# A change to a kernel

A Trainium2 kernel in raw Bass. Each change is traced through the code before it is run; then its result is given, and at the end why.

## The inputs

From the reference program:

~~~python
kernel_name = 'mk_xattn_ffn_d1_seqx_r4_6466b8'
~~~

The reference program's inputs, by name, type and shape:

~~~text
x: float32 [16, 128, 512]
ctx_2048: float32 [16, 128, 512]
L0_xattn_Wq: float32 [512, 512]
L0_xattn_Wk: float32 [128, 512]
L0_xattn_Wv: float32 [128, 512]
L0_xattn_Wfc: float32 [512, 512]
L0_xattn_bfc: float32 [512]
L0_ffn_w_gating: float32 [2, 512, 2048]
L0_ffn_w_linear: float32 [2048, 512]
~~~

## The kernel

This version passes the check below. Parts that the changes do not touch are left out, as marked.

~~~python
from contextlib import ExitStack
import concourse.bass as bass
from concourse import mybir
F32 = mybir.dt.float32
F32R = mybir.dt.float32r
F16 = mybir.dt.float16
BF16 = mybir.dt.bfloat16
FP8 = mybir.dt.float8e4
ALU = mybir.AluOpType
ACT = mybir.ActivationFunctionType
AX_X = mybir.AxisListType.X
AX_XY = mybir.AxisListType.XY
P = 128
D = 512
KT = D // P
BATCHES = 16
SEQ = 128
NB = 4
TOK = NB * SEQ
BLOCKS = BATCHES // NB
HEADS, GROUPS, HD = 32, 8, 16
HPG = HEADS // GROUPS
PAIRS = GROUPS // 2
HIDDEN = 2048
HT = HIDDEN // P
# ... lines 26 to 28 left out
TILES = NB * GROUPS
LAG = 3
PBUF = LAG + 1
VPARTS = 3
VW = VPARTS * HD + 1
UHEADS = 2 * HPG
USES = HEADS // UHEADS
CHUNK = 1024
MAX_ROWS = 4
SROWS = 96
W_KV, W_Q, W_FC, W_GATE, W_LIN = 0, 1, 3, 5, 5 + HT
CHUNKS = W_LIN + HT // 2
# ... lines 41 to 44 left out
W_SLOTS = 15
W_LAG = 4
W_BEFORE_MOVES = [(W_PLACES, 9), (9, 12), (12, W_SLOTS)]
W_AT_QUERY = [(5, 7), (7, 8), (8, 9), (9, 12)]
# ... lines 49 to 66 stand in the diff
        def sb(name, shape, dt):
            return ctx.enter_context(nc.sbuf_tensor(name, shape, dt))
        def shared(first, second):
            with ExitStack() as inner:
                a = [inner.enter_context(nc.sbuf_tensor(*s)) for s in first]
# ... lines 72 to 75 left out
        wk = sb("wk", [P, 2, KT, P], F32R)
        wv = sb("wv", [P, KT, 2, P], F32R)
        wq = sb("wq", [P, 2, KT, D], F32R)
        wfc = sb("wfc", [P, 2, KT, D], F32R)
        wgate8 = sb("wgate8", [P, HT, KT, 2, P], FP8)
        wlin8 = sb("wlin8", [P, HT, D], FP8)
        bias = sb("bias", [P, D], F32)
        ident = sb("ident", [P, P], F32)
# ... lines 84 to 86 left out
        stage2 = sb("stage2", [P, CHUNK], F32)
        xin = sb("xin", [P, NB, D], F32)
        x1 = sb("x1", [P, NB, D], F32)
        xn2 = sb("xn2", [P, D], F32)
        cin, khl = shared([("cin", [P, KT, TOK], F32)], [("khl", [P, 2, 2, TOK], F32R)])
        cq = sb("cq", [P, 2, KT, TOK], F32R)
        xT, p32, phi, plo = shared(
            [("xT", [P, 2, KT, TOK], F32R)],
            [("p32", [P, PBUF, TOK], F32), ("phi", [P, PBUF, TOK], F16), ("plo", [P, PBUF, TOK], F16)])
        parity = sb("parity", [P, 2], F32)
        spare = sb("spare", [P, 1], F32)
        xn, qs = shared([("xn", [P, NB, D], F32)], [("qs", [P, PAIRS, HPG, TOK], F32R)])
        ks = sb("ks", [P, PAIRS, 2, TOK], F32R)
        vt = sb("vt", [P, NB, GROUPS, VW], BF16)
# ... lines 101 to 107 stand in the diff
        orec = sb("orec", [P, 2, UHEADS], F32)
        ao = sb("ao", [P, D], F32)
        stage3, aoT = shared([("stage3", [P, CHUNK], F32)], [("aoT", [P, 2, KT, P], F32R)])
        x2T = sb("x2T", [P, KT, TOK], FP8)
        y = sb("y", [P, D], BF16)
        bn1 = sb("bn1", [P, NB, 6], F32)
        mv1 = sb("mv1", [P, NB, 2], F32)
        var1 = sb("var1", [P, NB], F32)
        rstd1 = sb("rstd1", [P, NB], F32)
        bn2 = sb("bn2", [P, 6], F32)
        mv2 = sb("mv2", [P, 2], F32)
        var2 = sb("var2", [P, 1], F32)
# ... lines 120 to 127 stand in the diff
        w_in = [sem(f"w_in{i}") for i in range(W_PLACES)]
        b_in = sem("b_in")
        k_stacked = sem("k_stacked")
        q_stacked = [sem(f"q_stacked{p}") for p in range(PAIRS)]
# ... lines 132 to 142 left out
        xT_done, xT_hi, xT_lo = sem("xT_done"), sem("xT_hi"), sem("xT_lo")
        k_done, k_hi, k_lo = sem("k_done"), sem("k_hi"), sem("k_lo")
# ... lines 145 to 148 left out
        s_done, max_ok, mhi_ok, mneg_ok, mT_done, mrow_ok = (
            sem("s_done"), sem("max_ok"), sem("mhi_ok"), sem("mneg_ok"), sem("mT_done"), sem("mrow_ok"))
        st_done, p32_ok, phi_ok, plo_ok = sem("st_done"), sem("p32_ok"), sem("phi_ok"), sem("plo_ok")
        pv_done, osum_ok, orec_ok, ao_ok = sem("pv_done"), sem("osum_ok"), sem("orec_ok"), sem("ao_ok")
        aoT_done, aoT_hi, aoT_lo, fc_done = sem("aoT_done"), sem("aoT_hi"), sem("aoT_lo"), sem("fc_done")
        x1_ok, stat2, mv2_ok, var2_ok, rstd2_ok, xn2_ok, x2T_done, x2T_ok = (
            sem("x1_ok"), sem("stat2"), sem("mv2_ok"), sem("var2_ok"), sem("rstd2_ok"), sem("xn2_ok"),
            sem("x2T_done"), sem("x2T_ok"))
# ... lines 157 to 159 left out
        lin_done, y_ok, out_ok = sem("lin_done"), sem("y_ok"), sem("out_ok")
        def tok(b):
            return slice(b * SEQ, (b + 1) * SEQ)
        def place_of(c):
            return c % W_PLACES if c < W_SLOTS else W_PLACES_LATE[c % len(W_PLACES_LATE)]
        def slot_chunk(n):
            c = W_SLOTS + n // 2
# ... lines 167 to 172 left out
                return x1[:, 2 * p - 4:2 * p - 2, :].rearrange("p b n -> p (b n)")
            return stage2[:, :] if p == 4 else stage3[:, :]
        def chunk_in(c):
# ... lines 176 to 183 stand in the diff
            def load_chunk(c):
                before = [e for e in range(c) if place_of(e) == place_of(c)]
                if before:
                    sp.wait_ge(w_used, before[-1] + 1)
                sp.dma_start(chunk_place(c), w_d[c]).then_inc(chunk_in(c)[0], 16)
            def stack_k(t):
                sp.wait_ge(k_lo, 2 * (t + 1))
                for pair in range(PAIRS):
                    for slot, part in enumerate((0, 0, 1)):
                        sp.dma_start(ks[32 * slot:32 * slot + 32, pair, :, :].bitcast(F32),
                                     khl[32 * pair:32 * pair + 32, part, :, :].bitcast(F32)).then_inc(k_stacked, 16)
            def stack_q(t):
                sp.wait_ge(q_lo, HPG * (t + 1))
                for pair in range(PAIRS):
                    for slot, part in enumerate((0, 1, 0)):
                        sp.dma_start(qs[32 * slot:32 * slot + 32, pair, :, :].bitcast(F32),
                                     cq[32 * pair:32 * pair + 32, part, :, :].bitcast(F32)).then_inc(q_stacked[pair], 16)
            def stack_max(t, i):
                sp.wait_ge(mrow_ok, NB * t + i + 1)
                n = PAIRS * HPG
                for r in range(MAX_ROWS):
                    sp.dma_start(qs[SROWS + r:SROWS + r + 1, :, :, tok(i)].rearrange("o a j k -> o (a j) k").bitcast(F32),
                                 mrow[r * n:(r + 1) * n, i % 2, :].bitcast(F32)).then_inc(m_stacked[i % 2], 16)
# ... lines 207 to 212 left out
            def residual_input(t, i):
                if not is_first(t):
                    sp.wait_ge(stored[i], 16 * t)
                elif i == 0:
                    sp.wait_ge(w_used, W_SLOTS)
                sp.dma_start(x1[:, i, :], x_d[t, i]).then_inc(x1_in[i], 16)
            def moves(t, last):
                first = is_first(t)
                for stage_n, stack in enumerate((stack_k, stack_q, lambda t: stack_max(t, 0))):
                    if first:
# ... lines 223 to 225 left out
                if not last:
                    sp.wait_ge(k_stacked, 16 * K_MOVES * (t + 1))
                    sp.dma_start(cin[:, :, :], ctx_d[t + 1]).then_inc(c_in, 16)
                    for b in range(NB):
                        next_input(t, b)
                for n in range(SLOTS):
# ... lines 232 to 239 stand in the diff
                        residual_input(t, i - 1)
                residual_input(t, NB - 1)
            for b in range(NB):
# ... lines 243 to 257 left out
        def _(pe):
            def three(out, a, b, first, last):
                pe.matmul(out, a[1], b[0], start=first, stop=False)
                pe.matmul(out, a[0], b[1], start=False, stop=False)
                return pe.matmul(out, a[0], b[0], start=False, stop=last)
            def project_k(t):
# ... lines 264 to 273 stand in the diff
                if not is_first(t):
                    pe.wait_ge(orec_ok, NB * USES * t)
                for b in range(NB):
                    out = O[b // 2][:, 2 * P * (b % 2):2 * P * (b % 2) + 2 * P]
                    for k in range(KT):
                        for part in (1, 0):
                            mm = pe.matmul(out, cq[:, part, k, tok(b)], wv[:, k, :, :].rearrange("p a n -> p (a n)"),
                                           start=k == 0 and part == 1, stop=k == KT - 1 and part == 0)
                    if b % 2:
# ... lines 283 to 302 stand in the diff
                    pe.wait_ge(q_lo, HPG * t + j - 1)
                for k in range(KT):
                    mm = three(A[j % 2][:, :], [wq[:, p, k, j * P:(j + 1) * P] for p in range(2)],
                               [xT[:, p, k, :] for p in range(2)], k == 0, k == KT - 1)
# ... lines 307 to 327 stand in the diff
                if g == 0:
                    pe.wait_ge(m_stacked[i % 2], 16 * MAX_ROWS * (NB // 2 * t + i // 2 + 1))
                    if is_first(t) and i == 0:
                        pe.wait_ge(sel_in, 1)
                if n >= 2:
                    pe.wait_ge(phi_ok, TILES * t + n - 1)
                pe.matmul(T[n % 2][:, :], ks[0:SROWS + MAX_ROWS, g // 2, g % 2, tok(i)],
                          qs[0:SROWS + MAX_ROWS, g // 2, :, tok(i)], start=True, stop=True).then_inc(st_done, 1)
            def weigh_values(t, n):
                i, g = divmod(n, GROUPS)
                m = n // 2
                pe.wait_ge(plo_ok, TILES * t + n + 1)
                if n == 0:
                    pe.wait_ge(v_ok, t + 1)
                if n % 2 == 0 and m >= 2:
                    pe.wait_ge(orec_ok, NB * USES * t + m - 1)
                for j in range(HPG):
# ... lines 345 to 347 left out
                    mm = pe.matmul(out, phi[:, n % PBUF, tok(j)], vt[:, i, g, :], start=False, stop=True)
                mm.then_inc(pv_done, 1)
            def turn_out(t, i, out=G[1]):
                pe.wait_ge(ao_ok, USES * (NB * t + i + 1))
                if i:
                    pe.wait_ge(x1_ok, NB * t + i)
                elif not is_first(t):
                    pe.wait_ge(ff_ok, HT * t)
                for k in range(KT):
                    mm = pe.transpose(out[:, k * P:(k + 1) * P], ao[:, k * P:(k + 1) * P], ident[:, :])
                mm.then_inc(aoT_done, 1)
            def project_out(t, i, lo=0, hi=KT, out=G[1]):
                if lo == 0:
                    pe.wait_ge(aoT_lo, NB * t + i + 1)
                    if is_first(t) and i == 0:
                        pe.wait_ge(w_used, W_FC + 2)
                for k in range(lo, hi):
                    mm = three(out[:, :], [aoT[:, p, k, :] for p in range(2)], [wfc[:, p, k, :] for p in range(2)],
# ... lines 366 to 376 stand in the diff
                for k in range(KT):
                    mm = pe.transpose((out or x2_bank[i])[:, k * P:(k + 1) * P], xn2[:, k * P:(k + 1) * P], ident[:, :])
                mm.then_inc(x2T_done, 1)
            turn = pe.alloc_register("turn")
            def in_register(value):
                if isinstance(value, int):
                    return value
                pe.reg_mov(turn, value)
                return turn
            def up_gate(f, u, step=None, lo=0, hi=NB):
                step = u if step is None else step
                cols = slice(lo * SEQ, hi * SEQ)
                count = in_register(HT * f + step if step else NB * f + hi)
                pe.wait_ge(w_used, W_LIN)
                pe.wait_ge(gate_ok if step else x2T_ok, count)
                if step and lo:
                    pe.wait_ge(x2T_ok, NB * f + hi)
                for k in range(KT):
                    mm = pe.matmul(G[0][:, cols], wgate8[:, u, k, 0, :], x2T[:, k, cols], start=k == 0, stop=k == KT - 1)
                mm.then_inc(gate_done, 1)
            def up_ff(f, u, step=None, lo=0, hi=NB):
                step = u if step is None else step
                cols = slice(lo * SEQ, hi * SEQ)
                if step:
                    count = in_register(HT * f + step)
                    pe.wait_ge(w_used, W_LIN)
                    pe.wait_ge(ff_ok, count)
                for k in range(KT):
                    mm = pe.matmul(G[1][:, cols], wgate8[:, u, k, 1, :], x2T[:, k, cols], start=k == 0, stop=k == KT - 1)
                mm.then_inc(ff_done, 1)
            def down(f, i, lo, hi, steps=HT, out=G[0]):
                if lo == hi:
                    return
                if lo == 0:
                    count = in_register(NB * f + i if i else HT * f + steps)
                    pe.wait_ge(w_used, CHUNKS)
                    pe.wait_ge(y_ok if i else act_ok, count)
                for h in range(lo, hi):
                    mm = pe.matmul(out[:, :], act8[:, h, tok(i)], wlin8[:, h, :], start=h == 0, stop=h == HT - 1)
                if hi == HT:
# ... lines 417 to 449 stand in the diff
                    if n < TILES:
# ... lines 451 to 474 stand in the diff
            step(BLOCKS - 1, True)
            f = BLOCKS - 1
            for step_n, (u, lo, hi) in enumerate(LAST_STEPS):
                up_gate(f, u, step_n, lo, hi)
                up_ff(f, u, step_n, lo, hi)
                if step_n == 0:
                    pe.wait_ge(mrow_ok, NB * BLOCKS)
                    turn_out(f, NB - 1, A[0])
                if step_n == 2:
                    project_out(f, NB - 1, out=A[0])
                if step_n == 5:
                    turn_x2(f, NB - 1, A[1])
            for i in range(NB):
                down(f, i, 0, HT, len(LAST_STEPS), G[i % 2])
        @block.scalar
        def _(act):
# ... lines 491 to 495 left out
            def context_hi(t, k):
                if k == 0:
                    act.wait_ge(c_in, 16 * (t + 1))
                    if not is_first(t):
                        for pair in range(PAIRS):
                            act.wait_ge(q_stacked[pair], 16 * Q_MOVES * t)
                act.copy(cq[:, 0, k, :], cin[:, k, :]).then_inc(c_hi, 1)
            def values_half(t):
                for h in range(2):
                    act.wait_ge(v_done, 2 * t + h + 1)
                    act.copy(vhalf[:, 2 * h:2 * h + 2, :],
                             O[h][:, :].rearrange("p (b a n) -> p b a n", b=2, a=2)[:, :, 1, :]).then_inc(v_half, 1)
            def values_hi(t):
                act.wait_ge(v_sum, 2 * t + 2)
                act.copy(vt[:, :, :, 0:HD], vsum[:, :, :].rearrange("p b (g d) -> p b g d", g=GROUPS)).then_inc(v_hi, 1)
            def values_mid(t):
                act.wait_ge(v_rest, t + 1)
                act.copy(vt[:, :, :, HD:2 * HD],
                         vrest[:, :, :].rearrange("p b (g d) -> p b g d", g=GROUPS)).then_inc(v_mid, 1)
            def xT_high(t, b):
# ... lines 516 to 522 stand in the diff
                    act.wait_ge(parity_ok, 1)
# ... lines 524 to 530 stand in the diff
            def max_rows(t, i):
                act.wait_ge(mT_done, NB * t + i + 1)
                act.copy(mrow[:, i % 2, :], A[0][0:64, 0:P]).then_inc(mrow_ok, 1)
            def weights(t, n):
                act.wait_ge(st_done, TILES * t + n + 1)
                if n >= PBUF:
                    act.wait_ge(plo_ok, TILES * t + n - PBUF + 1)
                act.activation(p32[:, n % PBUF, :], T[n % 2][:, :], ACT.Exp, scale=QUARTER).then_inc(p32_ok, 1)
                if n >= PBUF:
                    act.wait_ge(pv_done, TILES * t + n - PBUF + 1)
                act.activation(phi[:, n % PBUF, :], T[n % 2][:, :], ACT.Exp, scale=QUARTER).then_inc(phi_ok, 1)
            def out_hi(t, i, src=G[1]):
                if is_first(t) and i == 0:
# ... lines 544 to 552 stand in the diff
                cols = slice(lo * SEQ, hi * SEQ)
                b = step % 2
                act.wait_ge(gate_done, HT * f + step + 1)
                if step >= 2:
                    act.wait_ge(prod_ok, HT * f + step - 1)
                if step == 0:
                    act.wait_ge(v_ok, f + 2 if not (isinstance(f, int) and f == BLOCKS - 1) else BLOCKS)
                act.copy(gate[:, b, cols], G[0][:, cols]).then_inc(gate_ok, 1)
                act.wait_ge(ff_done, HT * f + step + 1)
                act.copy(ff[:, b, cols], G[1][:, cols]).then_inc(ff_ok, 1)
                act.wait_ge(gate_ok, HT * f + step + 1)
                act.activation(gate[:, b, cols], gate[:, b, cols], ACT.Gelu_apprx_tanh).then_inc(gelu_ok, 1)
            def down_out(f, i, src=G[0]):
# ... lines 566 to 568 left out
                act.copy(y[:, :], src[:, :]).then_inc(y_ok, 1)
# ... lines 570 to 577 left out
            def step(t, last):
                first = is_first(t)
                if first:
                    for k in range(KT):
                        context_hi(t, k)
                    for b in range(NB):
                        xT_high(t, b)
                    square_hi(W_Q, wq, 0)
                    square_hi(W_Q + 1, wq, 1)
                    keys_hi(t)
                    square_hi(W_FC, wfc, 0)
# ... lines 589 to 632 stand in the diff
            step(0, False)
            with act.Fori(1, BLOCKS - 1) as t:
# ... lines 635 to 637 left out
            for step_n, (u, lo, hi) in enumerate(LAST_STEPS):
                up_out(f, step_n, lo, hi)
                if step_n == 0:
                    out_hi(f, NB - 1, A[0])
                if step_n == 5:
                    x2_out(f, NB - 1, A[1])
            for i in range(NB):
                down_out(f, i, G[i % 2])
        @block.vector
        def _(dve):
            def low(dst, src, high):
                return dve.tensor_tensor(dst, src, high.bitcast(F32), ALU.subtract)
# ... lines 650 to 666 left out
            def chunk(c):
                if c < W_GATE:
                    square_lo(c, wfc, c - W_FC)
                else:
                    weight_fp8(c)
            def context_lo(t, k):
                dve.wait_ge(c_hi, KT * t + k + 1)
                low(cq[:, 1, k, :], cin[:, k, :], cq[:, 0, k, :]).then_inc(c_lo, 1)
            turn = dve.alloc_register("turn")
            def norm_stats(t, b):
                count = NB * t + b + 1
                dve.wait_ge(x_in[b], 16 * (t + 1))
                dve.bn_stats(bn1[:, b, :], xin[:, b, :]).then_inc(stat1, 1)
                if not isinstance(count, int):
                    dve.reg_mov(turn, count)
                    count = turn
                dve.wait_ge(consts, 1)
                dve.wait_ge(stat1, count)
                dve.bn_aggr(mv1[:, b, :], bn1[:, b, :]).then_inc(mv1_ok, 1)
                dve.wait_ge(mv1_ok, count)
                dve.tensor_scalar(var1[:, b:b + 1], mv1[:, b, 1:2], EPS, None, ALU.add).then_inc(var1_ok, 1)
            def norm_apply(t, b):
                dve.wait_ge(rstd1_ok, NB * t + b + 1)
                if b == 0 and not is_first(t):
                    dve.wait_ge(st_done, TILES * t)
                dve.tensor_scalar(xn[:, b, :], xin[:, b, :], mv1[:, b, 0:1], rstd1[:, b:b + 1],
                                  ALU.subtract, ALU.mult).then_inc(xn_ok, 1)
            def keys_lo(t):
                if is_first(t):
# ... lines 696 to 702 stand in the diff
                    dve.wait_ge(v_half, 2 * t + h + 1)
                    dve.tensor_tensor(vsum[:, 2 * h:2 * h + 2, :],
                                      O[h][:, :].rearrange("p (b a n) -> p b a n", b=2, a=2)[:, :, 0, :],
# ... lines 706 to 725 stand in the diff
                                         ALU.mult, ALU.subtract).then_inc(mneg_ok, 1)
            def sums(t, m):
                b = m % 2
                o = O[b][:, 0:UHEADS * VW].rearrange("p (h c) -> p h c", h=UHEADS)
                dve.wait_ge(pv_done, TILES * t + 2 * m + 2)
# ... lines 731 to 734 left out
            def divide(t, m):
                i, u = divmod(m, USES)
                b = m % 2
                if u == 0 and not (is_first(t) and i == 0):
                    dve.wait_ge(aoT_done, NB * t + i)
                dve.wait_ge(orec_ok, NB * USES * t + m + 1)
                dve.tensor_tensor(ao[:, u * P:(u + 1) * P].rearrange("p (h d) -> p h d", h=UHEADS),
                                  osum[:, b, :].rearrange("p (h d) -> p h d", h=UHEADS),
                                  orec[:, b, :].rearrange("p (h o) -> p h o", o=1).broadcast_to([P, UHEADS, HD]),
                                  ALU.mult).then_inc(ao_ok, 1)
            def out_lo(t, i, src=G[1]):
                dve.wait_ge(aoT_hi, NB * t + i + 1)
                low(aoT[:, 1, :, :], src[:, :].rearrange("p (k n) -> p k n", k=KT), aoT[:, 0, :, :]).then_inc(aoT_lo, 1)
            def residual(t, i, src=G[1]):
                dve.wait_ge(fc_done, NB * t + i + 1)
                dve.wait_ge(xb_ok, NB * t + i + 1)
                dve.tensor_tensor(x1[:, i, :], x1[:, i, :], src[:, :], ALU.add).then_inc(x1_ok, 1)
                dve.wait_ge(x1_ok, NB * t + i + 1)
                dve.bn_stats(bn2[:, :], x1[:, i, :]).then_inc(stat2, 1)
                dve.wait_ge(consts, 1)
                dve.wait_ge(stat2, NB * t + i + 1)
                dve.bn_aggr(mv2[:, :], bn2[:, :]).then_inc(mv2_ok, 1)
                dve.wait_ge(mv2_ok, NB * t + i + 1)
                dve.tensor_scalar(var2[:, :], mv2[:, 1:2], EPS, None, ALU.add).then_inc(var2_ok, 1)
            def norm2_apply(t, i):
                dve.wait_ge(rstd2_ok, NB * t + i + 1)
                dve.tensor_scalar(xn2[:, :], x1[:, i, :], mv2[:, 0:1], rstd2[:, 0:1],
                                  ALU.subtract, ALU.mult).then_inc(xn2_ok, 1)
            def product(f, step, lo=0, hi=NB):
                cols = slice(lo * SEQ, hi * SEQ)
                dve.wait_ge(gelu_ok, HT * f + step + 1)
                if step >= 2:
                    dve.wait_ge(act_ok, HT * f + step - 1)
                dve.tensor_tensor(prod[:, step % 2, cols], gate[:, step % 2, cols], ff[:, step % 2, cols],
                                  ALU.mult).then_inc(prod_ok, 1)
            def act_fp8(f, u, step=None, lo=0, hi=NB):
                step = u if step is None else step
                cols = slice(lo * SEQ, hi * SEQ)
                dve.wait_ge(w_used, CHUNKS)
                dve.wait_ge(prod_ok, HT * f + step + 1)
                dve.tensor_scalar(act8[:, u, cols], prod[:, step % 2, cols], FP8_MAX, -FP8_MAX, ALU.min, ALU.max,
                                  saturate=False).then_inc(act_ok, 1)
            def finish(f, i):
                dve.wait_ge(y_ok, NB * f + i + 1)
# ... lines 779 to 784 stand in the diff
                                      AX_XY, ALU.add).then_inc(parity_ok, 1)
                    for b in range(NB):
# ... lines 787 to 793 left out
                    for b in range(NB):
                        xT_low(t, b)
                    square_lo(W_Q, wq, 0)
                    square_lo(W_Q + 1, wq, 1)
                    keys_lo(t)
                    values_sum(t)
# ... lines 800 to 857 stand in the diff
                            norm_stats(t + 1, STATS_IN_SLOT[n])
                        if n in CONTEXT_IN_SLOT:
                            context_lo(t + 1, CONTEXT_IN_SLOT[n])
                        if n >= TILES:
# ... lines 862 to 869 stand in the diff
                weight_lo(W_KV, [(wk[:, 1, :, :], kv[0], wk[:, 0, :, :]), (wv[:, :, 1, :], kv[1], wv[:, :, 0, :])])
            step(0, False)
# ... lines 872 to 875 left out
            for step_n, (u, lo, hi) in enumerate(LAST_STEPS):
                product(f, step_n, lo, hi)
                act_fp8(f, u, step_n, lo, hi)
                if step_n == 0:
                    out_lo(f, NB - 1, A[0])
                if step_n == 2:
                    residual(f, NB - 1, A[0])
# ... lines 883 to 887 left out
        def _(pool):
# ... lines 889 to 906 left out
            def weights_lo(t, n):
                pool.wait_ge(phi_ok, TILES * t + n + 1)
# ... lines 909 to 915 left out
            def step(t, last):
                first = is_first(t)
                if first:
# ... lines 919 to 921 left out
                if not first:
                    norm2_rstd(t - 1, NB - 1)
                values_low(t)
                for n in range(SLOTS):
                    i, g = divmod(n, GROUPS)
                    if n < TILES:
# ... lines 928 to 934 stand in the diff
                add_bias(t, NB - 1)
            pool.memset(ident[:, :], 0.0).then_inc(filled, 1)
# ... lines 937 to 941 left out
            pool.affine_select(out=ident[:, :], in_=ident[:, :], compare_op=ALU.not_equal, fill=1.0, base=0,
                               pattern=[[-1, P]], channel_multiplier=1).then_inc(filled, 1)
            pool.wait_ge(filled, 3)
            rows = max_sel[SROWS:P, :, :]
# ... lines 946 to 956 left out
def kernel(**inputs):
# ... lines 958 to 964 left out
    wk = host("L0_xattn_Wk").T.reshape(KT, P, P).transpose(1, 0, 2)
# ... lines 966 to 985 left out
~~~

## The check

Each version is built for the chip and then run in the instruction-level simulator with its race detector on. The run must end, and the outputs must be finite and agree with the reference within bounds. A version can fail by a data race, a semaphore race, a deadlock, NaN or inf, wrong values, a read of memory that it has not written, or a refusal by the build. The simulator fills memory that was never written with NaN and refuses most reads of bytes that still belong to an earlier tile. The race detector takes semaphore waits and drains, with what follows from them, as order. Queue order serves between TensorE's matmuls and transposes, except in the row-tile case below; on another engine it does not order a compute instruction's write after an earlier compute instruction's read, whatever the distance. It also counts as data races, when nothing orders them, two engines on one PSUM bank and 32-partition quadrant, reads included; two matmuls from different row tiles of one tiling mode into one bank and quadrant; and two Pool instructions in which different Q7 cores both read or both write the same 16 partitions, the cores being counted from each operand's start partition. A wait on an engine's compute instruction covers its earlier compute instructions. Most reads of SBUF or PSUM bytes last written under another tensor's name are refused, padding included.

## Change 1, to the kernel above

~~~diff
--- before.py
+++ after.py
@@ -49,18 +49,44 @@
 SLOTS = TILES + LAG + 1
 K_MOVES = PAIRS * 3
 Q_MOVES = 3
-SCORES_BESIDE = {4: [(0, 0), (0, 1)], 5: [(0, 2), (0, 3)], 6: [(0, 4), (0, 5)], 7: [(0, 6), (0, 7)],
-                 10: [(1, 0)], 11: [(1, 1)], 12: [(1, 2)], 13: [(1, 3)], 14: [(1, 4)], 15: [(1, 5)]}
-SCORES_IN_SLOT = {0: (1, 6), 1: (1, 7)}
-SCORES_IN_SLOT.update({2 + s: (2, s) for s in range(GROUPS)})
-SCORES_IN_SLOT.update({11 + s: (3, s) for s in range(GROUPS)})
-MAX_BESIDE = 9
-MAX_IN_SLOT = {2: 1, 11: 2, 20: 3}
+SCORE_ORDER = {
+    True: [(b, 2 * pair + h) for pair in range(PAIRS) for b in range(2) for h in range(2)]
+    + [(b, s) for b in range(2, NB) for s in range(GROUPS)],
+    False: [(b, s) for b in range(NB) for s in range(GROUPS)],
+}
+BESIDE = {
+    True: {u: 2 for u in range(4, 16)},
+    False: {4: 2, 5: 2, 6: 2, 7: 2, 8: 0, 9: 0, 10: 1, 11: 1, 12: 2, 13: 2, 14: 2, 15: 2},
+}
+IN_SLOT = {
+    True: {n: 1 for n in (8, 9, 10, 11, 12, 13, 14, 15)},
+    False: {n: 1 for n in (0, 2, 3, 4, 6, 7, 9, 10, 11, 12, 13, 14, 15, 16)},
+}
+MAX_BESIDE = {True: 12, False: 9}
+NEGATED_IN_SLOT = {True: {4: 2, 16: 3}, False: {8: 2, 17: 3}}
+MAX_IN_SLOT = {True: {2: 1, 6: 2, 20: 3}, False: {2: 1, 10: 2, 20: 3}}
+def score_table(first):
+    order, n, beside, in_slot, before = SCORE_ORDER[first], 0, {}, {}, {}
+    for u in range(HT):
+        if u == MAX_BESIDE[first]:
+            before[0] = n
+        k = BESIDE[first].get(u, 0)
+        beside[u] = order[n:n + k]
+        n += k
+    for slot in range(TILES):
+        if slot in MAX_IN_SLOT[first]:
+            before[MAX_IN_SLOT[first][slot]] = n
+        k = IN_SLOT[first].get(slot, 0)
+        in_slot[slot] = order[n:n + k]
+        n += k
+    assert n == TILES
+    return beside, in_slot, before
+SCORES = {first: score_table(first) for first in (True, False)}
 LAST_STEPS = ([(u, 0, NB - 1) for u in range(HT // 2)] + [(u, NB - 1, NB) for u in range(HT // 2)]
               + [(u, 0, NB) for u in range(HT // 2, HT)])
 CONTEXT_IN_SLOT = {20: 0, 22: 1, 28: 2, 30: 3}
 STATS_IN_SLOT = {23: 0, 25: 1, 27: 2, 31: 3}
-K_SLOT = TILES + 1
+K_SLOT = TILES
 def xattn_ffn_kernel(nc, x_d, ctx_d, w_d, bfc_d, out_d):
     ctx = ExitStack()
     with ctx:
@@ -101,7 +127,7 @@
         vhalf, vsum, vrest, gate, ff, prod = shared(
             [("vhalf", [P, NB, P], F32), ("vsum", [P, NB, P], F32), ("vrest", [P, NB, P], F32)],
             [("gate", [P, 2, TOK], BF16), ("ff", [P, 2, TOK], BF16), ("prod", [P, 2, TOK], BF16)])
-        mx = sb("mx", [P, 2, PAIRS, HPG], F32)
+        mx = sb("mx", [P, 2, 2, PAIRS, HPG], F32)
         mneg = sb("mneg", [P, P], F32R)
         mrow = sb("mrow", [64, 2, P], F32R)
         osum = sb("osum", [P, 2, P], F32)
@@ -120,8 +146,9 @@
         rstd2 = sb("rstd2", [P, 1], F32)
         bank = [ctx.enter_context(nc.psum_tensor(f"bank{i}", [P, D], F32)) for i in range(8)]
         A, T, O, G = bank[0:2], bank[2:4], bank[4:6], bank[6:8]
-        x_banks = [A[0], A[1], G[0], G[1]]
-        x2_bank = [A[1], A[1], T[1], G[1]]
+        x_bank = [T[0], G[0], A[1], T[1]]
+        k_bank = A[0]
+        x2_bank = [A[1], A[1], T[0], G[1]]
         x_in = [sem(f"x_in{b}") for b in range(NB)]
         x1_in = [sem(f"x1_in{b}") for b in range(NB)]
         c_in = sem("c_in")
@@ -176,8 +203,8 @@
             return w_in[place_of(c)], 16 * sum(place_of(e) == place_of(c) for e in range(c + 1))
         def is_first(t):
             return isinstance(t, int) and t == 0
-        def x_bank(t, b):
-            return x_banks[b] if is_first(t) else A[b % 2]
+        def position(t, i, s):
+            return SCORE_ORDER[is_first(t)].index((i, s))
         block = ctx.enter_context(nc.Block())
         @block.sync
         def _(sp):
@@ -232,8 +259,8 @@
                     i, g = divmod(n, GROUPS)
                     if first and slot_chunk(n):
                         load_chunk(slot_chunk(n))
-                    if n - 1 in MAX_IN_SLOT:
-                        stack_max(t, MAX_IN_SLOT[n - 1])
+                    if n - 1 in MAX_IN_SLOT[first]:
+                        stack_max(t, MAX_IN_SLOT[first][n - 1])
                     if g == 0 and i and not first:
                         store(t - 1, i - 1)
                     if g == 2 and 1 <= i < NB:
@@ -264,10 +291,10 @@
                 if is_first(t):
                     pe.wait_ge(w_used, W_KV + 1)
                 else:
-                    pe.wait_ge(phi_ok, TILES * t)
+                    pe.wait_ge(mrow_ok, NB * t)
                 for k in range(KT):
                     pe.wait_ge(c_lo, KT * t + k + 1)
-                    mm = three(T[0][:, :], [wk[:, p, k, :] for p in range(2)], [cq[:, p, k, :] for p in range(2)],
+                    mm = three(k_bank[:, :], [wk[:, p, k, :] for p in range(2)], [cq[:, p, k, :] for p in range(2)],
                                k == 0, k == KT - 1)
                 mm.then_inc(k_done, 1)
             def project_v(t):
@@ -283,20 +310,22 @@
                         mm.then_inc(v_done, 1)
             def turn_x(t, b):
                 pe.wait_ge(xn_ok, NB * t + b + 1)
-                if b == 0 and not is_first(t):
-                    pe.wait_ge(mrow_ok, NB * t)
-                if b == 1 and not is_first(t):
-                    pe.wait_ge(x2T_ok, NB * t - 2)
-                if b >= 2 and not is_first(t):
-                    pe.wait_ge(xT_lo, NB * t + b - 1)
+                if not is_first(t):
+                    if b == 0 or b == 3:
+                        pe.wait_ge(phi_ok, TILES * t)
+                    elif b == 1:
+                        pe.wait_ge(y_ok, NB * (t - 1))
+                    elif b == 2:
+                        pe.wait_ge(x2T_ok, NB * t - 2)
                 if is_first(t) and b == 0:
                     pe.wait_ge(consts, 1)
                 for k in range(KT):
-                    mm = pe.transpose(x_bank(t, b)[:, k * P:(k + 1) * P], xn[:, b, k * P:(k + 1) * P], ident[:, :])
+                    mm = pe.transpose(x_bank[b][:, k * P:(k + 1) * P], xn[:, b, k * P:(k + 1) * P], ident[:, :])
                 mm.then_inc(xT_done, 1)
             def project_q(t, j):
                 if j == 0:
                     pe.wait_ge(xT_lo, NB * t + NB)
+                    pe.wait_ge(k_lo, 2 * (t + 1))
                     if is_first(t):
                         pe.wait_ge(w_used, W_Q + 2)
                 if j >= 2:
@@ -307,21 +336,23 @@
                 mm.then_inc(q_done, 1)
             def scores(t, i, s):
                 pair, j0 = s // 2, 2 * (s % 2)
-                n = GROUPS * i + s
+                n = position(t, i, s)
                 if n == 0:
                     pe.wait_ge(k_stacked, 16 * K_MOVES * (t + 1))
                 if i == 0 and s % 2 == 0:
                     pe.wait_ge(q_stacked[pair], 16 * Q_MOVES * (t + 1))
                 if n >= 2:
                     pe.wait_ge(max_ok, TILES * t + n - 1)
-                if i and s == 1:
-                    pe.wait_ge(mrow_ok, NB * t + i)
+                for turned, before in SCORES[is_first(t)][2].items():
+                    if before <= n < before + 2 and n % 2:
+                        pe.wait_ge(mrow_ok, NB * t + turned + 1)
                 for j in range(2):
-                    mm = pe.matmul(A[(s + 1) % 2][:, 2 * SEQ * j:2 * SEQ * (j + 1)], qs[0:SROWS, pair, j0 + j, tok(i)],
+                    mm = pe.matmul(A[(n + 1) % 2][:, 2 * SEQ * j:2 * SEQ * (j + 1)], qs[0:SROWS, pair, j0 + j, tok(i)],
                                    ks[0:SROWS, pair, :, tok(i)], start=True, stop=True)
                 mm.then_inc(s_done, 1)
             def turn_max(t, i):
                 pe.wait_ge(mneg_ok, NB * t + i + 1)
+                pe.wait_ge(max_ok, TILES * t + SCORES[is_first(t)][2][i])
                 pe.transpose(A[0][:, 0:P], mneg[:, :].bitcast(F32), ident[:, :]).then_inc(mT_done, 1)
             def scores_t(t, n):
                 i, g = divmod(n, GROUPS)
@@ -366,11 +397,13 @@
                                k == 0, k == KT - 1)
                 if hi == KT:
                     mm.then_inc(fc_done, 1)
-            def turn_x2(t, i, out=None):
+            def turn_x2(t, i, out=None, last=False):
                 if i == 0:
                     pe.wait_ge(max_ok, TILES * (t + 1) - 1)
                 elif i == 1:
                     pe.wait_ge(x2T_ok, NB * t + 1)
+                elif i == 2 and not last:
+                    pe.wait_ge(xT_lo, NB * (t + 1) + 1)
                 elif i == 2:
                     pe.wait_ge(phi_ok, TILES * (t + 1))
                 pe.wait_ge(xn2_ok, NB * t + i + 1)
@@ -417,33 +450,34 @@
                     mm.then_inc(lin_done, 1)
             def step(t, last):
                 first = is_first(t)
+                beside, in_slot, _ = SCORES[first]
                 if first:
                     for b in range(NB):
                         turn_x(t, b)
                     project_k(t)
                     project_v(t)
                 else:
-                    turn_x(t, 1)
+                    turn_x(t, 2)
+                    turn_x(t, 3)
+                    project_v(t)
                     turn_out(t - 1, NB - 1)
-                    turn_x(t, 2)
-                    project_v(t)
-                    turn_x(t, 3)
-                    project_out(t - 1, NB - 1)
+                    turn_x2(t - 1, NB - 2)
                 for j in range(HPG):
                     project_q(t, j)
-                    if j == 1 and not first:
+                    if j == 0 and not first:
+                        project_out(t - 1, NB - 1)
+                    if j == 2 and not first:
                         turn_x2(t - 1, NB - 1)
                 for u in range(HT):
-                    beside = SCORES_BESIDE.get(u, [])
                     if not first:
                         up_gate(t - 1, u)
-                    if u == MAX_BESIDE:
+                    if u == MAX_BESIDE[first]:
                         turn_max(t, 0)
-                    for i, s in beside[:1]:
+                    for i, s in beside[u][:1]:
                         scores(t, i, s)
                     if not first:
                         up_ff(t - 1, u)
-                    for i, s in beside[1:]:
+                    for i, s in beside[u][1:]:
                         scores(t, i, s)
                 for n in range(SLOTS):
                     i, g = divmod(n, GROUPS)
@@ -451,24 +485,27 @@
                         scores_t(t, n)
                     if not first and n < TILES:
                         down(t - 1, i, *(LIN_PIECES if i else LIN_PIECES_FIRST)[g])
-                    if n in MAX_IN_SLOT:
-                        turn_max(t, MAX_IN_SLOT[n])
-                    if n in SCORES_IN_SLOT:
-                        scores(t, *SCORES_IN_SLOT[n])
+                    if n in MAX_IN_SLOT[first]:
+                        turn_max(t, MAX_IN_SLOT[first][n])
+                    for b, s in in_slot.get(n, []):
+                        scores(t, b, s)
                     if 0 <= n - LAG < TILES:
                         weigh_values(t, n - LAG)
-                    if g == 4 and 1 <= i < NB:
+                    if g == 5 and 1 <= i < NB:
                         turn_out(t, i - 1)
-                    if g == 6 and 1 <= i < NB:
-                        project_out(t, i - 1, 0, KT // 2)
-                    if g == 7 and 1 <= i < NB:
-                        project_out(t, i - 1, KT // 2, KT)
-                    if g == 3 and i >= 2:
+                    if g < 2 and i >= 2:
+                        project_out(t, i - 2, g * KT // 2, (g + 1) * KT // 2)
+                    if g == 5 and 2 <= i < NB:
                         turn_x2(t, i - 2)
-                    if n == K_SLOT and not last:
-                        project_k(t + 1)
-                if not last:
-                    turn_x(t + 1, 0)
+                    if not last:
+                        if n == K_SLOT:
+                            project_k(t + 1)
+                        if n == TILES + 1:
+                            turn_x(t + 1, 0)
+                        if n == TILES + 3:
+                            turn_x(t + 1, 1)
+                if last:
+                    turn_x2(t, NB - 2, last=True)
             step(0, False)
             with pe.Fori(1, BLOCKS - 1) as t:
                 step(t, False)
@@ -516,7 +553,7 @@
                 act.wait_ge(xT_done, NB * t + b + 1)
                 if b == 0 and not is_first(t):
                     act.wait_ge(pv_done, TILES * t)
-                act.copy(xT[:, 0, :, tok(b)], x_bank(t, b)[:, :].rearrange("p (k n) -> p k n", k=KT)).then_inc(xT_hi, 1)
+                act.copy(xT[:, 0, :, tok(b)], x_bank[b][:, :].rearrange("p (k n) -> p k n", k=KT)).then_inc(xT_hi, 1)
             def keys_hi(t):
                 act.wait_ge(k_done, t + 1)
                 if is_first(t):
@@ -524,7 +561,7 @@
                 if not is_first(t):
                     act.wait_ge(k_stacked, 16 * K_MOVES * t)
                 for a in range(2):
-                    act.activation(khl[:, 0, a, :], T[0][:, :], ACT.Identity, scale=parity[:, a:a + 1]).then_inc(k_hi, 1)
+                    act.activation(khl[:, 0, a, :], k_bank[:, :], ACT.Identity, scale=parity[:, a:a + 1]).then_inc(k_hi, 1)
             def queries_hi(t, j):
                 act.wait_ge(q_done, HPG * t + j + 1)
                 act.copy(cq[:, 0, j, :], A[j % 2][:, :]).then_inc(q_hi, 1)
@@ -544,9 +581,14 @@
                     act.wait_ge(w_used, W_SLOTS)
                 act.wait_ge(aoT_done, NB * t + i + 1)
                 act.copy(aoT[:, 0, :, :], src[:, :].rearrange("p (k n) -> p k n", k=KT)).then_inc(aoT_hi, 1)
+            turn = act.alloc_register("turn")
             def x2_out(t, i, src=None):
+                count = NB * t + i + 1
+                if not isinstance(count, int):
+                    act.reg_mov(turn, count)
+                    count = turn
                 act.wait_ge(consts, 1)
-                act.wait_ge(x2T_done, NB * t + i + 1)
+                act.wait_ge(x2T_done, count)
                 act.activation(x2T[:, :, tok(i)], (src or x2_bank[i])[:, :].rearrange("p (k n) -> p k n", k=KT), ACT.Copy,
                                saturate=False).then_inc(x2T_ok, 1)
             def up_out(f, step, lo=0, hi=NB):
@@ -589,44 +631,49 @@
                     square_hi(W_FC + 1, wfc, 1)
                     values_half(t)
                 else:
-                    xT_high(t, 1)
+                    xT_high(t, 2)
+                    xT_high(t, 3)
+                    values_half(t)
                     out_hi(t - 1, NB - 1)
-                    xT_high(t, 2)
-                    values_half(t)
-                    xT_high(t, 3)
+                    x2_out(t - 1, NB - 2)
                 values_hi(t)
                 values_mid(t)
                 if not first:
                     act.activation(spare[:, :], parity[:, 0:1], ACT.Gelu_apprx_tanh)
                 for j in range(HPG):
                     queries_hi(t, j)
-                    if j == 1 and not first:
+                    if j == 2 and not first:
                         x2_out(t - 1, NB - 1)
                 if first:
                     select_rows()
                 for u in range(HT):
                     if not first:
                         up_out(t - 1, u)
-                    if u == MAX_BESIDE:
+                    if u == MAX_BESIDE[first]:
                         max_rows(t, 0)
                 for n in range(SLOTS):
                     i, g = divmod(n, GROUPS)
-                    if n in MAX_IN_SLOT:
-                        max_rows(t, MAX_IN_SLOT[n])
-                    if g == 5 and 1 <= i < NB:
+                    if n in MAX_IN_SLOT[first]:
+                        max_rows(t, MAX_IN_SLOT[first][n])
+                    if g == 6 and 1 <= i < NB:
                         out_hi(t, i - 1)
                     if n < TILES:
                         weights(t, n)
-                    if g == 6 and not first:
+                    if g == 6 and not first and i < NB:
                         down_out(t - 1, i)
-                    if g == 3 and i >= 2:
+                    if g == 5 and 2 <= i < NB:
                         x2_out(t, i - 2)
                     if n in CONTEXT_IN_SLOT and not last:
                         context_hi(t + 1, CONTEXT_IN_SLOT[n])
-                    if n == K_SLOT and not last:
-                        keys_hi(t + 1)
-                if not last:
-                    xT_high(t + 1, 0)
+                    if not last:
+                        if n == K_SLOT:
+                            keys_hi(t + 1)
+                        if n == TILES + 1:
+                            xT_high(t + 1, 0)
+                        if n == TILES + 3:
+                            xT_high(t + 1, 1)
+                if last:
+                    x2_out(t, NB - 2)
             half = KT * P
             weight_hi(W_KV, [(wk[:, 0, :, :], chunk_place(W_KV)[:, 0:half].rearrange("p (k n) -> p k n", k=KT)),
                              (wv[:, :, 0, :], chunk_place(W_KV)[:, half:2 * half].rearrange("p (k n) -> p k n", k=KT))])
@@ -696,7 +743,7 @@
                     dve.wait_ge(parity_ok, 1)
                 dve.wait_ge(k_hi, 2 * (t + 1))
                 for a in range(2):
-                    dve.scalar_tensor_tensor(khl[:, 1, a, :], T[0][:, :], parity[:, a:a + 1], khl[:, 0, a, :].bitcast(F32),
+                    dve.scalar_tensor_tensor(khl[:, 1, a, :], k_bank[:, :], parity[:, a:a + 1], khl[:, 0, a, :].bitcast(F32),
                                              ALU.mult, ALU.subtract).then_inc(k_lo, 1)
             def values_sum(t):
                 for h in range(2):
@@ -706,20 +753,23 @@
                                       vhalf[:, 2 * h:2 * h + 2, :], ALU.add).then_inc(v_sum, 1)
             def xT_low(t, b):
                 dve.wait_ge(xT_hi, NB * t + b + 1)
-                low(xT[:, 1, :, tok(b)], x_bank(t, b)[:, :].rearrange("p (k n) -> p k n", k=KT),
+                low(xT[:, 1, :, tok(b)], x_bank[b][:, :].rearrange("p (k n) -> p k n", k=KT),
                     xT[:, 0, :, tok(b)]).then_inc(xT_lo, 1)
             def queries_lo(t, j):
                 dve.wait_ge(q_hi, HPG * t + j + 1)
                 low(cq[:, 1, j, :], A[j % 2][:, :], cq[:, 0, j, :]).then_inc(q_lo, 1)
             def maxima(t, i, s):
                 pair, j0 = s // 2, 2 * (s % 2)
-                dve.wait_ge(s_done, TILES * t + GROUPS * i + s + 1)
-                dve.tensor_reduce(mx[:, :, pair, j0:j0 + 2].rearrange("p a j -> p j a"),
-                                  A[(s + 1) % 2][:, :].rearrange("p (j a k) -> p j a k", j=2, a=2),
+                n = position(t, i, s)
+                dve.wait_ge(s_done, TILES * t + n + 1)
+                dve.tensor_reduce(mx[:, i % 2, :, pair, j0:j0 + 2].rearrange("p a j -> p j a"),
+                                  A[(n + 1) % 2][:, :].rearrange("p (j a k) -> p j a k", j=2, a=2),
                                   AX_X, ALU.max).then_inc(max_ok, 1)
             def negated(t, i):
-                flat = mx[:, :, :, :].rearrange("p a r j -> p (a r j)")
-                dve.wait_ge(max_ok, TILES * t + GROUPS * (i + 1))
+                flat = mx[:, i % 2, :, :, :].rearrange("p a r j -> p (a r j)")
+                dve.wait_ge(max_ok, TILES * t + position(t, i, GROUPS - 1) + 1)
+                if i or not is_first(t):
+                    dve.wait_ge(mT_done, NB * t + i)
                 dve.tensor_scalar(mneg[:, 0:HEADS], flat, NEG, None, ALU.mult).then_inc(mhi_ok, 1)
                 dve.wait_ge(mhi_ok, NB * t + i + 1)
                 dve.scalar_tensor_tensor(mneg[:, HEADS:2 * HEADS], flat, NEG, mneg[:, 0:HEADS].bitcast(F32),
@@ -779,6 +829,7 @@
                 dve.tensor_tensor(x1[:, i, :], x1[:, i, :], y[:, :], ALU.add).then_inc(out_ok, 1)
             def step(t, last):
                 first = is_first(t)
+                beside, in_slot, _ = SCORES[first]
                 if first:
                     dve.wait_ge(consts, 1)
                     dve.tensor_reduce(parity[:, :], ident[:, :].rearrange("p (k a d) -> p a k d", k=PAIRS, a=2),
@@ -800,58 +851,60 @@
                     chunk(W_FC)
                     chunk(W_FC + 1)
                 else:
-                    xT_low(t, 1)
+                    xT_low(t, 2)
+                    xT_low(t, 3)
+                    values_sum(t)
                     out_lo(t - 1, NB - 1)
-                    xT_low(t, 2)
-                    values_sum(t)
-                    xT_low(t, 3)
-                    residual(t - 1, NB - 1)
                 for j in range(HPG):
                     queries_lo(t, j)
                     if first:
                         for c in range(*W_AT_QUERY[j]):
                             chunk(c)
                     elif j == 0:
+                        residual(t - 1, NB - 1)
+                    elif j == 1:
                         norm2_apply(t - 1, NB - 1)
                 for u in range(HT):
-                    beside = SCORES_BESIDE.get(u, [])
-                    for i, s in beside[:1]:
+                    for i, s in beside[u][:1]:
                         maxima(t, i, s)
                     if u and not first:
                         product(t - 1, u - 1)
                         act_fp8(t - 1, u - 1)
-                    for i, s in beside[1:]:
+                    for i, s in beside[u][1:]:
                         maxima(t, i, s)
-                    if beside and beside[-1] == (0, GROUPS - 1):
+                    if (0, GROUPS - 1) in beside[u]:
                         negated(t, 0)
-                        if first:
-                            for c in range(W_AT_QUERY[-1][1], W_SLOTS):
-                                chunk(c)
+                    if first and u == HT - 1:
+                        for c in range(W_AT_QUERY[-1][1], W_SLOTS):
+                            chunk(c)
+                    if u == HT - 1:
+                        negated(t, 1)
                 if not first:
                     product(t - 1, HT - 1)
                     act_fp8(t - 1, HT - 1)
                 for n in range(SLOTS):
                     i, g = divmod(n, GROUPS)
                     m, odd = divmod(n - LAG - 2, 2)
-                    if g == 2 and i >= 2:
+                    if g == 4 and i >= 2:
                         norm2_apply(t, i - 2)
-                    dividing = not odd and 0 <= m < NB * USES
-                    if dividing:
+                    summing = not odd and 0 <= m < NB * USES
+                    if summing:
                         sums(t, m)
-                    if n in SCORES_IN_SLOT:
-                        b, s = SCORES_IN_SLOT[n]
+                    for b, s in in_slot.get(n, []):
                         maxima(t, b, s)
-                    if dividing:
+                    if summing and m % USES:
                         divide(t, m)
-                    if n in SCORES_IN_SLOT and s == GROUPS - 1:
-                        negated(t, b)
+                    if g == 6 and i < NB:
+                        divide(t, m)
+                    if n in NEGATED_IN_SLOT[first]:
+                        negated(t, NEGATED_IN_SLOT[first][n])
                     if first and slot_chunk(n - W_LAG):
                         chunk(slot_chunk(n - W_LAG))
                     if g == 7 and not first:
                         finish(t - 1, i)
-                    if g == 5 and 1 <= i < NB:
+                    if g == 6 and 1 <= i < NB:
                         out_lo(t, i - 1)
-                    if g == 0 and i >= 2:
+                    if g == 2 and i >= 2:
                         residual(t, i - 2)
                     if not last:
                         if n in STATS_IN_SLOT:
@@ -862,8 +915,11 @@
                             norm_apply(t + 1, n - TILES)
                         if n == K_SLOT + 1:
                             keys_lo(t + 1)
-                if not last:
-                    xT_low(t + 1, 0)
+                        if n == TILES + 2:
+                            xT_low(t + 1, 0)
+                        if n == TILES + 3:
+                            xT_low(t + 1, 1)
+                norm2_apply(t, NB - 2)
             half = KT * P
             kv = [chunk_place(W_KV)[:, h * half:(h + 1) * half].rearrange("p (k n) -> p k n", k=KT) for h in range(2)]
             def keys_values_lo():
@@ -928,7 +984,7 @@
                         weights_lo(t, n)
                     if g == 4 and 1 <= i < NB:
                         add_bias(t, i - 1)
-                    if g == 0 and i >= 2:
+                    if g == 2 and i >= 2:
                         norm2_rstd(t, i - 2)
                     if n in STATS_IN_SLOT and not last:
                         norm_rstd(t + 1, STATS_IN_SLOT[n])
~~~

### Trace

1. Inventory, in diff order.
- Constants: per-first tables `SCORE_ORDER`, `BESIDE`, `IN_SLOT`, `MAX_*`; `K_SLOT` 33 to 32.
- Buffers and banks: `mx` doubled; `x_bank` is T0, G0, A1, T1; `k_bank` is A0; `x2_bank[2]` is T0.
- SP: `stack_max` slots come from the new table.
- PE: changed waits in `project_k`, `turn_x`, `project_q`, `scores`, `turn_max`, `turn_x2`; the step body is reordered.
- ACT: new banks, register `turn`, reordered step body.
- DVE: `maxima` and `negated` use `mx[:, i % 2]`; divide, residual and norm2 move; the block head is reordered.
- Pool: `norm2_rstd(t, i - 2)` moves from g 0 to g 2.

2. Does the score table count to 32? First: `BESIDE` has u 4..15 at 2 each, 24, plus 8 slots, 32. Otherwise 8+0+2+8 = 18, plus 14 slots, 32. The assert holds both times.

3. Can `mx` be overwritten before `negated` has read it? In the first block batch 2 starts at position 16, issued at u=12 after `turn_max(t, 0)`, which waits on `mneg_ok`. `maxima` waits on `s_done` of that score, so the earlier read is covered. Batch 3 starts at position 24, first-block slot 8, after `turn_max(t, 1)` at slot 2. In a later block, position 16 falls at u=15 after `turn_max` at u=9, and position 24 at slot 9 after slot 2. `mneg` itself gets the new `mT_done` wait. Both buffers stay ordered.

4. Is A0 safe around the maxima transposes? `turn_max` waits on `max_ok` up to `before`. In the first block, before[0] = 16: position 16 goes to A1, and 17 to A0 after `mrow_ok` 1. before[1] and before[2] are both 24, and position 25 waits on `mrow_ok` 2 and 3. `turn_max(t, 2)` is at slot 6 and position 24 at slot 8, so the needed row copy is already issued. No collision.

5. Bank reuse at the block edge.
- `project_k(t+1)` at slot 32 waits on `mrow_ok` 4(t+1), the last reader of A0.
- `turn_x(t+1, 0)` in T0 waits on `phi_ok` 32(t+1).
- `turn_x(t+1, 1)` in G0 waits on `y_ok` 4t, all of `down(t-1)`.
- `turn_x(t, 2)` in A1 waits on `x2T_ok` 4t-2.
- `project_q` j=0 waits on `xT_lo` and on `k_lo`, which frees A0.
- `turn_x2(t-1, 2)` in T0 waits on `xT_lo` 4t+1, the read of T0 by `xT_low(t, 0)`. Its copy out precedes `max_rows(t, 0)` on ACT, so `scores_t(t, 0)` is covered through `m_stacked`.

6. Divisions: USES = 4. Sums m runs at slot 5+2m. Divide of m = 0, 4, 8, 12 runs when g == 6: n=6 gives divmod(1, 2) = (0, 1), n=14 gives m=4, n=22 gives 8, n=30 gives 12. Each m is divided once, in order. `turn_out(t, 0)` at n=13 needs `ao_ok` 4, met by m=3 at n=11; divide m=4 at n=14 then waits on `aoT_done` 1. This closes.

7. Can `xn2` or `mv2` be rewritten too early? `residual(t, 1)` at n=26 waits on `fc_done` from PE slot 25, after `turn_x2(t, 0)` at slot 21, which waited on `xn2_ok`. `residual(t, 2)` at 34 follows PE 33, after `turn_x2(t, 1)` at 29. `residual(t-1, 3)` waits on `project_out(t-1, 3)`, which PE issues after `turn_x2(t-1, 2)`. Covered.

8. Now the head of block t=1, the first non-first block, engine by engine.
- PE: turn_x 2, 3; project_v; turn_out(0, 3); turn_x2(0, 2); project_q(1, 0); project_out(0, 3); project_q(1, 1).
- ACT: xT_high 2, 3; values_half; out_hi(0, 3); x2_out(0, 2); `values_hi(t)`; `values_mid(t)`; then `queries_hi(t, 0)`.
- DVE: xT_low 2, 3; values_sum; out_lo(0, 3); `queries_lo(t, 0)`; then `residual(t - 1, NB - 1)`; `queries_lo(t, 1)`; norm2_apply(0, 3).
- Pool, unaltered: `norm2_rstd(t - 1, NB - 1)`, then `values_low(t)`.

9. Do these four orders form a cycle? DVE stands at `dve.wait_ge(q_hi, HPG * t + j + 1)`, value 5. Only `queries_hi(1, 0)` raises `q_hi` from 4 to 5, and ACT issues it after `values_mid(1)`. That begins `act.wait_ge(v_rest, t + 1)`, value 2. `vrest` is the remainder left after the high part. The DVE non-first head is printed whole and makes no `vrest`, nor does ACT, and PE writes no SBUF. The remaining producer is Pool's `values_low(1)`, whose body is left out. It stands after `norm2_rstd(0, 3)`. That body is also left out, but it forms `rstd2` from `var2`, whose fourth value is written, with `var2_ok`, only by `residual(0, 3)`. On DVE `residual(0, 3)` comes after `queries_lo(1, 0)`, the blocked instruction.

10. Could another value release one link? `var2_ok` stands at 3 after block 0: residuals 0, 1, 2 ran at slots 18, 26, 34. `v_rest` stands at 1. PE is not blocking: `project_q(1, 0)` has no `q_lo` wait at j=0, and `project_out(0, 3)` gets `aoT_lo` 4 from the earlier `out_lo`, so `fc_done` reaches 4. DVE cannot reach that wait, because its queue is strict FIFO, as the Trainium skill's tensor engine page says of VectorE, ScalarE and GpSimdE. In the old order `residual(t - 1, NB - 1)` stood before the query loop, which fed Pool first. Moving it past `queries_lo(t, 0)` closes the ring.

11. Does block 0 meet its own stall or race? It has no `norm2_rstd` ahead of `values_low(0)` and no residual in its query loop. At its end, xT_high(1, 0) waits on `pv_done` 32 while PE moves on to slot 34, and `xT_low(1, 0)` comes after `residual(0, 2)`, whose `fc_done` is already issued. Block 0 drains.

12. Weighing: tables, banks and divisions close. The ring DVE `queries_lo(1, 0)`, ACT `values_mid(1)`, Pool `norm2_rstd(0, 3)`, DVE `residual(0, 3)` does not depend on timing. It rests on two unprinted Pool bodies, but the printed producers and consumers leave little room for another reading. The forecast is a hang at the head of the second block.

Verdict before the run: it deadlocks (chance of passing: 5 in 100).

### Result

The version passed the check.

## Why change 1 passed

A near version deadlocked:

~~~text
DeadlockException: Deadlock detected!
simulate(): machine quiescent with 16 timeline(s) still parked — deadlock:
  core 0 I-145: parked on SemWait { wait: SyncWait { sync_type: semaphore, id: 162, ant_name: Some("mrow_ok"), wait_mode: sem_ge_imm, wait_value: Some(3), wait_reg: None }, receive_overhead_ns: 0 }
  core 0 I-3770: parked on SemWait { wait: SyncWait { sync_type: semaphore, id: 161, ant_name: Some("mT_done"), wait_mode: sem_ge_imm, wait_value: Some(3), wait_reg: None }, receive_overhead_ns: 8 }
[cut]
~~~

From that version to this one:

~~~diff
--- before.py
+++ after.py
@@ -64,5 +64,6 @@
 }
 MAX_BESIDE = {True: 12, False: 9}
-MAX_IN_SLOT = {True: {2: 1, 11: 2, 20: 3}, False: {2: 1, 11: 2, 20: 3}}
+NEGATED_IN_SLOT = {True: {4: 2, 16: 3}, False: {8: 2, 17: 3}}
+MAX_IN_SLOT = {True: {2: 1, 6: 2, 20: 3}, False: {2: 1, 10: 2, 20: 3}}
 def score_table(first):
     order, n, beside, in_slot, before = SCORE_ORDER[first], 0, {}, {}, {}
@@ -896,7 +897,6 @@
                     if g == 6 and i < NB:
                         divide(t, m)
-                    for b in range(NB):
-                        if (b, GROUPS - 1) in in_slot.get(n, []):
-                            negated(t, b)
+                    if n in NEGATED_IN_SLOT[first]:
+                        negated(t, NEGATED_IN_SLOT[first][n])
                     if first and slot_chunk(n - W_LAG):
                         chunk(slot_chunk(n - W_LAG))
~~~

The easiest place to break was the negation of batch 2 in the first block. `SCORE_ORDER[True]` puts batch 2 at positions 16 to 23. `BESIDE[True]` covers positions 0 to 23, so no slot carries `(2, 7)`.

The near version called `negated(t, b)` in the slots only where `(b, GROUPS - 1) in in_slot.get(n, [])`. `negated(0, 2)` was therefore never emitted, and `mneg_ok` could not reach 3 for `turn_max(0, 2)`. Without that transpose `mT_done` stays at 2 and `mrow_ok` at 2. The message shows waits for 3 on both. Likely waiters are `stack_max(0, 2)` for `mrow_ok`, and `max_rows(0, 2)` for `mT_done`; the message names no engine.

Here `NEGATED_IN_SLOT[True] = {4: 2, 16: 3}` emits both calls. `negated(0, 2)` at slot 4 needs `max_ok` 24 and `mT_done` 2, the latter from `turn_max(0, 1)` at slot 2. PE turns batch 2 at slot 6. Position 31 is reduced at slot 15, before `negated(0, 3)` at 16. In later blocks position 23 falls in slot 7 and position 31 in slot 16, before calls at 8 and 17.

The deciding rule comes from the code: every waited count needs an emitted increment that does not depend on that wait.

On a chip. No chip run of this version is shown, and a pass in the simulator leaves that open.

The trace in hindsight. Step 9 went wrong. It treated `values_low(1)` as what raises `v_rest`, by elimination, although three Pool step lines before `norm2_rstd(t - 1, NB - 1)` are left out, and a producer may stand there. The printed code has separate `v_hi`, `v_mid` and `v_rest` stages, and `vt` has three parts, so "low" need not mean the `vrest` producer. The run refutes the ring; a `vrest` write ahead of `norm2_rstd` is the likely reading, but it is not printed. Steps 10 and 12 built a near-certain hang on that guess.

The real hazard was hardly visited. Step 1 omitted `NEGATED_IN_SLOT`. Step 4 took `mrow_ok` 3 as supplied because `turn_max(t, 2)` is at slot 6, without asking which call gives `mneg_ok` 3. Counting `negated` calls per batch from the two tables would have answered that. The bank, table and division counts in steps 2, 5 and 6 hold.

To carry over. When table-driven work moves between two loops, count for each batch that every dependent call is still emitted exactly once and before its waiter. Do not assign an unseen semaphore increment to a helper by its name and then call the resulting cycle certain.
